# A change to a kernel

A Trainium2 kernel in raw Bass. Each change is traced through the code before it is run; then its result is given, and at the end why.

## The inputs

From the reference program:

~~~python
kernel_name = 'mk_cond_seq_d1_seqx_r2_d9c5c8'
~~~

The reference program's inputs, by name, type and shape:

~~~text
x: float32 [2, 2048, 512]
cond_1024: float32 [2, 512]
L0_cond_Wc: float32 [512, 3072]
L0_cond_bc: float32 [3072]
L0_cond_Wq: float32 [512, 512]
L0_cond_bq: float32 [512]
L0_cond_Wk: float32 [512, 512]
L0_cond_bk: float32 [512]
L0_cond_Wv: float32 [512, 512]
L0_cond_bv: float32 [512]
L0_cond_Wo: float32 [512, 512]
L0_cond_bo: float32 [512]
L0_cond_W1: float32 [512, 2048]
L0_cond_b1: float32 [2048]
L0_cond_W2: float32 [2048, 512]
L0_cond_b2: float32 [512]
~~~

## The kernel

This version passes the check below. Parts that the changes do not touch are left out, as marked.

~~~python
import concourse.bass as bass
from concourse import mybir
from contextlib import ExitStack
F32 = mybir.dt.float32
F32R = mybir.dt.float32r
ALU = mybir.AluOpType
ACT = mybir.ActivationFunctionType
AX = mybir.AxisListType
P = 128
B, S, H = 2, 2048, 512
NH = 16
DH = H // NH
# ... lines 13 to 15 left out
HPG = P // DH
G = NH // HPG
TOK = 512
TT = TOK // P
NBLK = B * S // TOK
BPB = S // TOK
NKT = S // P
# ... lines 23 to 28 left out
    def __init__(self, nc, ctx, name):
        self.parts = ctx.enter_context(nc.sbuf_tensor(f"{name}_parts", [P, KT, TOK], F32R))
        size = KT * TOK * 4
        self.plain = nc.alloc_sbuf_tensor_at(f"{name}_plain", [P, KT, TOK], F32, offset=nc.sbuf_base - size)
class Shared:
    def __init__(self, nc, ctx):
        def sb(name, shape):
            return ctx.enter_context(nc.sbuf_tensor(name, shape, F32))
        self.ident = sb("ident", [P, P])
        self.ones = sb("ones", [P, P])
# ... lines 39 to 43 left out
        self.q_parts = nc.dram_tensor("q_parts", [B * G, P, 2, S], F32, kind="Internal").ap()
        self.k_parts = nc.dram_tensor("k_parts", [B * G, P, 2, S], F32, kind="Internal").ap()
        self.v_rows = nc.dram_tensor("v_rows", [B * S, H], F32, kind="Internal").ap()
        self.inv_rows = nc.dram_tensor("inv_rows", [HPG, TOK], F32, kind="Internal").ap()
        self.y_cols = nc.dram_tensor("y_cols", [B * G, P, S], F32, kind="Internal").ap()
class Late:
    def __init__(self, nc, ctx):
        self.space = [Space(nc, ctx, f"late{n}") for n in range(3)]
        self.wo = ctx.enter_context(nc.sbuf_tensor("wo", [P, KT, H], F32))
def load_stacked(sp, dst, src, parts, group, tok, done):
    for r, part in enumerate(parts):
        sp.dma_start(dst[r * DH:(r + 1) * DH, :, :].bitcast(F32),
                     src[bass.ds(group, 1), :, part, tok:tok + TOK].rearrange("a (h c) n -> c (a h) n", c=DH)).then_inc(done, 16)
def project(nc, sh, x, c, Wc, bc, Wq, bq, Wk, bk, Wv, bv, b1, bo, b2):
    with ExitStack() as ctx:
        def sb(name, shape, dt=F32):
            return ctx.enter_context(nc.sbuf_tensor(name, shape, dt))
        def pb(name, shape):
            return ctx.enter_context(nc.psum_tensor(name, shape, F32))
        def sem(name):
            return ctx.enter_context(nc.semaphore(name))
# ... lines 65 to 110 left out
        PARTS = (0, 1, 3, 4, 2, 5)
# ... lines 112 to 188 left out
        def _(v):
# ... lines 190 to 236 left out
            def mod_columns(e, column, one):
                v.wait_ge(g_done, RESULTS[e] + 1)
                part = PARTS[e]
                for b in range(B):
                    last = v.tensor_tensor(sh.mod[:, b, column:column + KT], g_bank[:, :].rearrange("p (t b) -> p b t", t=H // 2)[:, b, 0:KT],
                                           sh.vecs[:, ROW_BC + part * KT:ROW_BC + (part + 1) * KT], ALU.add)
                if one:
                    after(last)
                    last = v.tensor_scalar(sh.mod[:, :, column:column + KT], sh.mod[:, :, column:column + KT], 1.0, None, ALU.add)
# ... lines 246 to 269 left out
            def body(k, i, q, has_next):
                if has_next:
                    norm(k + 1, i + q, 1 - q)
                split_qk(k, range(N_QK // 2))
                if has_next:
                    split_xm(k + 1, 1 - q)
                split_qk(k, range(N_QK // 2, N_QK))
# ... lines 277 to 286 left out
        def _(act):
            act.wait_ge(vecs_ready, 1)
            act.wait_ge(const_ready, 5)
            act.activation(c_silu[:, :, 0:B], sh.vecs[:, ROW_C:ROWS].rearrange("p (b s) -> p s b", s=KT), ACT.Silu).then_inc(silu_ready, 1)
            def take_rows(e):
# ... lines 292 to 294 left out
                act.activation(c_part[:, e % 2, :], c_bank[:, :], ACT.Copy).then_inc(c_taken, 1)
            def modulate(k, b, t0=0):
                for t in range(KT):
                    act.wait_ge(t_done, KT * k + t + 1)
                    act.wait_ge(xm_split, KT * k + t + 1)
                    act.activation(xm[:, t % 2, :], t_bank[t % 2][:, :], ACT.Identity,
                                   scale=sh.mod[:, bass.ds(b, 1), SCALE_MSA + t].rearrange("p a -> p (a)"),
                                   bias=sh.mod[:, bass.ds(b, 1), SHIFT_MSA + t].rearrange("p a -> p (a)")).then_inc(t_taken, 1)
# ... lines 303 to 314 left out
            def body(k, next_b, has_next):
# ... lines 316 to 326 left out
                for t in range(TT):
                    act.wait_ge(mm_done, 1 + PER_BLOCK * k + N_QK + t + 1)
                    act.wait_ge(v_stored[t % 2], 16 * (k * TT // 2 + t // 2) + 1)
                    act.activation(v_out[:, t % 2, :], mm_bank[(N_QK + t) % 4][:, :], ACT.Copy).then_inc(mm_taken, 1)
# ... lines 331 to 334 left out
            for i in range(0, NBLK // 2 - 1):
                for q in range(2):
                    body(2 * i + q, (2 * i + q + 1) // BPB, True)
            body(NBLK - 2, B - 1, True)
            body(NBLK - 1, 0, False)
        @block.tensor
        def _(pe):
            pe.wait_ge(rows_in, 16 * 6)
            pe.wait_ge(const_ready, 5)
            pe.transpose(c_bank[:, 0:ROWS], rows[:, :], sh.ident[0:ROWS, 0:ROWS]).then_inc(rows_t, 1)
            def part_rows(e):
# ... lines 346 to 348 left out
                for s in range(KT):
                    last = pe.matmul(c_bank[s * P // KT:(s + 1) * P // KT, :], c_silu[:, s, :], wc[:, e % 2, s, :], start=True, stop=True)
                last.then_inc(c_done, 1)
            def part_columns(e):
# ... lines 353 to 355 left out
                for t in range(KT):
                    last = pe.matmul(g_bank[:, t * B:(t + 1) * B], c_part[:, e % 2, t * P:(t + 1) * P], select[:, :], start=True, stop=True)
                last.then_inc(g_done, 1)
# ... lines 359 to 362 left out
            def transposes(k, q):
                pe.wait_ge(xn_ready, k + 1)
                for t in range(KT):
                    pe.wait_ge(t_taken, KT * k + t + 1)
                    for s in range(TT):
                        last = pe.transpose(t_bank[t % 2][:, s * P:(s + 1) * P], xb[:, q, s, t * P:(t + 1) * P], sh.ident[:, :])
                    last.then_inc(t_done, 1)
            def three(bank, hi_l, lo_l, hi_r, lo_r):
                for t in range(KT):
                    pe.matmul(bank, hi_l(t), hi_r(t), start=(t == 0), stop=False)
                    pe.matmul(bank, hi_l(t), lo_r(t), start=False, stop=False)
                    last = pe.matmul(bank, lo_l(t), hi_r(t), start=False, stop=(t == KT - 1))
                last.then_inc(mm_done, 1)
            def products(k, q, ms):
                for m in ms:
                    pe.wait_ge(mm_taken, PER_BLOCK * k + m + 1)
                    pe.wait_ge(w_split[m % 2 if m < N_QK else 2], 1)
                    bank = mm_bank[m % 4][:, :]
                    if m < N_QK:
                        n, g = m % 2, m // 2
                        three(bank, lambda t: w_hi[:, n, t, g * P:(g + 1) * P], lambda t: w_lo[:, n, t, g * P:(g + 1) * P],
                              lambda t: xm_hi[:, q, t, :], lambda t: xm_lo[:, q, t, :])
                    else:
                        s = m - N_QK
                        three(bank, lambda t: xm_hi[:, q, t, s * P:(s + 1) * P], lambda t: xm_lo[:, q, t, s * P:(s + 1) * P],
                              lambda t: w_hi[:, 2, t, :], lambda t: w_lo[:, 2, t, :])
            def body(k, q, has_next):
                pe.wait_ge(xm_split, 2 + KT * (k + 1))
                products(k, q, range(N_QK // 2))
                if has_next:
                    transposes(k + 1, 1 - q)
                products(k, q, range(N_QK // 2, PER_BLOCK))
# ... lines 395 to 403 left out
                    body(2 * i + q, q, True)
            body(NBLK - 2, 0, True)
            pe.wait_ge(xm_split, 2 + KT * NBLK)
            for m in range(PER_BLOCK):
                products(NBLK - 1, 1, (m,))
                for at, e in ROWS_AT:
                    if at == m:
                        part_rows(e)
                for at, e, b in RESULT_AT:
                    if at == m:
                        part_columns(e) if e < 4 else part_wide(e, b)
STACK = 3 * DH
Q_PARTS, K_PARTS = (0, 0, 1), (0, 1, 0)
# ... lines 417 to 425 stand in the diff
            return ctx.enter_context(nc.sbuf_tensor(name, shape, dt))
        def pb(name, shape):
            return ctx.enter_context(nc.psum_tensor(name, shape, F32))
        def sem(name):
            return ctx.enter_context(nc.semaphore(name))
        km_space, qm_space = [*sh.space[1:3], *late.space[0:2]], [sh.space[0], late.space[2]]
        km = [t.parts for t in km_space]
        ks = sb("ks", [STACK + 1, HPG, S], F32R)
        qm = [t.parts for t in qm_space]
        qs = [sb(f"qs{u}", [STACK + 1, HPG, TOK], F32R) for u in range(2)]
        vs = sb("vs", [P, NKT, P])
        probs = sb("probs", [P, RING, HPG, TOK])
        low_sum = sb("low_sum", [P, 4, 2, TOK])
        high_sum = sb("high_sum", [P, 2, 2, TOK])
# ... lines 440 to 453 stand in the diff
        qm_in = [sem(f"qm_in{u}") for u in range(2)]
        qs_in = [sem(f"qs_in{u}") for u in range(2)]
        row_in = [sem(f"row_in{u}") for u in range(2)]
# ... lines 457 to 485 stand in the diff
            def load_km(group, c):
                load_stacked(sp, km[c], sh.k_parts, K_PARTS, group, c * TOK, km_in[c])
# ... lines 488 to 816 stand in the diff
            return ctx.enter_context(nc.sbuf_tensor(name, shape, dt))
        def pb(name, shape):
            return ctx.enter_context(nc.psum_tensor(name, shape, F32))
        def sem(name):
            return ctx.enter_context(nc.semaphore(name))
        w1_raw = [t.plain for t in (*sh.space[1:3], *late.space[0:2])]
        w2_raw = sb("w2_raw", [P, MT, H])
        w1_hi, w1_lo = sb("w1_hi", [P, 2, KT, P], F32R), sb("w1_lo", [P, 2, KT, P], F32R)
        w2_hi, w2_lo = sb("w2_hi", [P, 2, H], F32R), sb("w2_lo", [P, 2, H], F32R)
        wo_hi, wo_lo = sb("wo_hi", [P, KT, H], F32R), sb("wo_lo", [P, KT, H], F32R)
        yb = sh.space[0].plain
        y_hi, y_lo = sb("y_hi", [P, KT, TOK], F32R), sb("y_lo", [P, KT, TOK], F32R)
# ... lines 829 to 837 left out
        acc_bank = [pb(f"acc_bank{t}", [P, H]) for t in range(TT)]
        up_bank = [pb(f"up_bank{n}", [P, TOK]) for n in range(2)]
        o_bank = pb("o_bank", [P, H])
        t_bank = pb("t_bank", [P, TOK])
        w2_in = [sem(f"w2_in{c}") for c in range(4)]
        y_in = [sem(f"y_in{g}") for g in range(G)]
# ... lines 844 to 858 left out
        def gate(b, which):
            return sh.gates[:, bass.ds(b, 1), which, :].rearrange("p a n -> p (a n)")
        @block.sync
        def _(sp):
            def load_y(k):
                group, tok = sp.snap(k // BPB * G), sp.snap(k % BPB * TOK)
                for g in range(G):
                    sp.dma_start(yb[:, g, :], sh.y_cols[bass.ds(group + g, 1), :, bass.ds(tok, TOK)].rearrange("a p n -> p (a n)")).then_inc(y_in[g], 16)
# ... lines 867 to 872 left out
            def body(k, i, q, load_next):
                if load_next:
                    sp.wait_ge(y_split, KT * (k + 2))
                    load_y(k + 2)
                for t in range(TT):
                    sp.wait_ge(out_ready, TT * k + t + 1)
                    sp.dma_start(out_blocks[k, t], xb[q][:, t, :]).then_inc(stored[q], 16)
                if load_next:
                    sp.wait_ge(stored[q], 16 * TT * (i + 1))
                    sp.dma_start(xb[q][:, :, :], x_blocks[k + 2]).then_inc(x_in[q], 16)
# ... lines 883 to 890 left out
        def _(pool):
            for s, n in ((wo_done, 1), (wo_taken, 1), (t_taken, 1), (xm_split, 4), (up_done, 2), (up_taken, 2),
                         (h_split, 2), (down_done, 2), (acc_taken, 4)):
                pool.sem_inc(s, n)
            for s in (x_in[0], *y_in):
                pool.sem_inc(s, 16)
            pool.memset(neg_half[:, :], -0.5).then_inc(half_ready, 1)
            pool.wait_ge(half_ready, 1)
            def bias_x(i, q, b, t):
                if t == 0:
                    pool.wait_ge(x_in[q], 16 * (i + 1))
                pool.tensor_tensor(xb[q][:, t, :], xb[q][:, t, :], gate(b, GBO), ALU.add).then_inc(x_biased, 1)
# ... lines 903 to 905 left out
            def bias_x1(k, q, b, t):
                if t == 0:
                    pool.wait_ge(xn_ready, k + 1)
                pool.tensor_tensor(xb[q][:, t, :], xb[q][:, t, :], gate(b, GB2), ALU.add).then_inc(x1_biased, 1)
# ... lines 910 to 916 left out
            def body(k, i, q, b, has_next):
                for j in range(MT):
                    n = MT * k + j
                    if has_next or j < MT - 2:
                        split_w1(n + 2, (j + 2) % MT)
                    if has_next or j < MT - 1:
                        split_w2(n + 1, (j + 1) % MT)
                    if has_next:
                        if 2 <= j < 2 + TT:
                            bias_x(i, 1 - q, b, j - 2)
                        if j == 8:
                            root(k + 1)
                        if 9 <= j < 9 + TT:
                            bias_x1(k + 1, 1 - q, b, j - 9)
# ... lines 931 to 946 left out
        def _(v):
# ... lines 948 to 963 left out
            def variance(k):
                v.wait_ge(norm_step, (TT + 1) * k + TT)
                v.sem_inc(stats_seen, 1)
                for t in range(TT):
                    last = v.bn_aggr(mv[:, t, :], stats[:, t, :])
# ... lines 969 to 971 left out
            def normalise(k, q):
                v.wait_ge(rstd_ready, k + 1)
                for t in range(TT):
                    last = v.tensor_scalar(xn[:, t, :], xb[q][:, t, :], mv[:, t, 0:1], rstd[:, t:t + 1], ALU.subtract, ALU.mult)
                last.then_inc(xn_ready, 1)
# ... lines 977 to 1064 left out
            def body(k, next_b, has_next):
                for j in range(MT):
                    gelu(MT * k + j, j)
                    if has_next and j == 0:
                        bias_y(k + 1)
                    if has_next and 10 <= j < 10 + KT:
                        modulate(k + 1, next_b, j - 10)
# ... lines 1072 to 1125 left out
            def body(k, has_next):
                for j in range(MT):
                    up(k, j)
                    if j:
                        down(k, j - 1)
                    if has_next and 3 <= j < 3 + TT:
                        project_out(k + 1, j - 3)
                    if has_next and 10 <= j < 10 + KT:
                        transposes(k + 1, j - 10)
                down(k, MT - 1)
# ... lines 1136 to 1147 left out
        sh = Shared(nc, ctx)
# ... lines 1149 to 1153 left out
def kernel(**inputs):
# ... lines 1155 to 1159 left out
    for name in _INS:
        a = np.ascontiguousarray(inputs[name])
        arrays[f"in_{name}"] = a
        args.append(nc.dram_tensor(f"in_{name}", a.shape, mybir.dt.from_np(a.dtype), kind="ExternalInput").ap())
# ... lines 1164 to 1167 left out
~~~

## The check

Each version is built for the chip and then run in the instruction-level simulator with its race detector on. The run must end, and the outputs must be finite and agree with the reference within bounds. A version can fail by a data race, a semaphore race, a deadlock, NaN or inf, wrong values, a read of memory that it has not written, or a refusal by the build. The simulator fills memory that was never written with NaN and refuses most reads of bytes that still belong to an earlier tile.

## Change 1, to the kernel above

~~~diff
--- before.py
+++ after.py
@@ -417,9 +417,43 @@
 N_IT = B * G * BPB
 N_MAX = BPB * HPG * TT
 CHUNK = TOK // P
-N_PAIR = NKT // 2
+N_SC = HPG * NKT
 N_TILES = N_IT * NKT
+N_BLOCKS = N_TILES // 2
+N_QUADS = N_TILES // 4
+QPI = NKT // 4
+LAST_QUAD = N_QUADS - QPI
 RING = 5
+LEAD, BEFORE = 12, 3
+def max_steps(i):
+    steps = [[("max", i + 1, n)] if i + 1 < N_IT else [] for n in range(LEAD, N_MAX)]
+    steps += [[("max", i + 2, n)] if i + 2 < N_IT else [] for n in range(LEAD)]
+    if i + 1 < N_IT:
+        steps[N_MAX - LEAD + BEFORE - 1].append(("row", i + 1))
+    return steps
+def due_quad(b):
+    return (b - 3) // 2 if b >= 3 and b % 2 == 1 else None
+class MaxRing:
+    BANKS = 4
+    def __init__(self):
+        uses = [("max", 0, n) for n in range(N_MAX)] + [("max", 1, n) for n in range(BEFORE)] + [("row", 0)]
+        uses += [("max", 1, n) for n in range(BEFORE, LEAD)]
+        for i in range(N_IT):
+            steps = max_steps(i)
+            for s in range(N_MAX):
+                uses += steps[s]
+                b, within = divmod(N_SC * i + s, 2 * HPG)
+                if within == 2 * HPG - 1 and due_quad(b) is not None and due_quad(b) <= LAST_QUAD:
+                    uses.append(("sum", due_quad(b)))
+        self.bank, self.count, self.free_after = {}, {}, {}
+        counts = {"vector": 0, "scalar": 0}
+        after = []
+        for at, use in enumerate(uses):
+            reader = "scalar" if use[0] == "sum" else "vector"
+            counts[reader] += 1
+            self.bank[use], self.count[use] = at % self.BANKS, counts[reader]
+            after.append((reader, counts[reader]))
+            self.free_after[use] = after[at - self.BANKS] if at >= self.BANKS else None
 def attend(nc, sh, late, x, Wo, W1):
     with ExitStack() as ctx:
         def sb(name, shape, dt=F32):
@@ -440,14 +474,14 @@
         part_max = sb("part_max", [P, 2, HPG * TT, BPB])
         neg_max = sb("neg_max", [P, HPG * TT])
         neg_max_row = sb("neg_max_row", [HPG * TT, P], F32R)
-        y_raw = sb("y_raw", [P, 2, TOK])
-        d_raw, inv = sb("d_raw", [P, TOK]), sb("inv", [P, TOK])
-        d_small, inv_small = sb("d_small", [P, HPG * TOK // P]), sb("inv_small", [P, HPG * TOK // P])
-        y_out = sb("y_out", [P, 2, TOK])
+        y_buf = sb("y_buf", [P, TOK])
+        d_raw, inv = sb("d_raw", [P, QPI, TOK]), sb("inv", [P, TOK])
+        d_small, d_total = sb("d_small", [P, QPI, HPG * TOK // P]), sb("d_total", [P, HPG * TOK // P])
+        inv_small = sb("inv_small", [P, HPG * TOK // P])
         s_bank = [pb(f"s_bank{n}", [P, TOK]) for n in range(3)]
         y_bank = pb("y_bank", [P, TOK])
-        d_bank = pb("d_bank", [P, TOK])
-        m_bank = [pb(f"m_bank{n}", [P, TOK]) for n in range(3)]
+        m_bank = [pb(f"m_bank{n}", [P, TOK]) for n in range(MaxRing.BANKS)]
+        ring = MaxRing()
         km_in = [sem(f"km_in{c}") for c in range(BPB)]
         ks_in = [sem(f"ks_in{c}") for c in range(BPB)]
         v_in = [sem(f"v_in{c}") for c in range(BPB)]
@@ -457,29 +491,19 @@
         ones_row = sem("ones_row")
         s_done, p_done, av_done, d_done = sem("s_done"), sem("p_done"), sem("av_done"), sem("d_done")
         low_ready, high_step, last_low_ready = sem("low_ready"), sem("high_step"), sem("last_low_ready")
-        LAST = N_TILES // 4 - NKT // 4
-        def lows(c, n):
-            return (low_ready, 2 * c + n) if c < LAST else (last_low_ready, 2 * (c - LAST) + n)
         y_taken, d_taken, y_normed, inv_ready = sem("y_taken"), sem("d_taken"), sem("y_normed"), sem("inv_ready")
-        d_moved, small_ready, inv_stored, inv_in = sem("d_moved"), sem("small_ready"), sem("inv_stored"), sem("inv_in")
-        y_stored = [sem(f"y_stored{u}") for u in range(2)]
+        d_moved, d_summed, small_ready = sem("d_moved"), sem("d_summed"), sem("small_ready")
+        inv_stored, inv_in, y_stored = sem("inv_stored"), sem("inv_in"), sem("y_stored")
         m_done, m_taken, neg_ready = sem("m_done"), sem("m_taken"), sem("neg_ready")
         wo_in, next_in = sem("wo_in"), sem("next_in")
-        LEAD = 12
-        N_QUAD, N_SC = N_PAIR // 2, HPG * NKT
-        M_USES = N_MAX + 1
-        BEFORE = 3
-        def place(i, n):
-            return n + (1 if n >= BEFORE or (isinstance(i, int) and i == 0) else 0)
-        def place_transposed(i):
-            return 0 if isinstance(i, int) and i == N_IT - 1 else BEFORE
-        def max_done(i, n):
-            return M_USES * i + place(i, n)
-        def transposed_done(i):
-            return M_USES * (i + 1) + place_transposed(i)
-        TAKEN = 3
-        def before(at):
-            return 2 if at < 2 else 3
+        def low_heads(c):
+            return slice(0, 2) if c % 2 == 0 else slice(2, 4)
+        def high_heads(c):
+            return slice(2, 4) if c % 2 == 0 else slice(0, 2)
+        def lows(c, n):
+            return (low_ready, 2 * c + n) if c < LAST_QUAD else (last_low_ready, 2 * (c - LAST_QUAD) + n)
+        def low_slot_free(c, half):
+            return c - 1 + half if c % 2 == 0 else c - 1
         block = ctx.enter_context(nc.Block())
         @block.sync
         def _(sp):
@@ -488,329 +512,329 @@
             def load_ks(group, c):
                 load_stacked(sp, ks[:, :, c * TOK:(c + 1) * TOK], sh.k_parts, K_PARTS, group, c * TOK, ks_in[c])
             def load_v(group, c):
-                row, col = sp.snap(group // G * S + c * TOK), sp.snap(group % G * P)
+                row, col = group // G * S + c * TOK, group % G * P
                 sp.dma_start(vs[:, c * CHUNK:(c + 1) * CHUNK, :],
-                             sh.v_rows[bass.ds(row, TOK), bass.ds(col, P)].rearrange("(t p) n -> p t n", p=P)).then_inc(v_in[c], 16)
-            def load_qm(group, qt):
-                u = qt % 2
-                load_stacked(sp, qm[u], sh.q_parts, Q_PARTS, group, qt * TOK, qm_in[u])
-            def load_qs(group, qt):
-                u = qt % 2
-                load_stacked(sp, qs[u], sh.q_parts, Q_PARTS, group, qt * TOK, qs_in[u])
-            def load_row(u):
-                sp.dma_start(qs[u][STACK:STACK + 1, :, :].rearrange("a h n -> a (h n)").bitcast(F32),
-                             neg_max_row[:, :].bitcast(F32)).then_inc(row_in[u], 16)
-            def iteration(group, qt, last_group):
-                i = BPB * group + qt
-                following = [(group + (qt + d) // BPB, (qt + d) % BPB) for d in (1, 2)]
-                there = [not (last_group and qt + d >= BPB) for d in (1, 2)]
-                if there[1]:
-                    sp.wait_ge(m_done, max_done(i, N_MAX - 1))
-                    load_qm(*following[1])
-                if there[0]:
-                    sp.wait_ge(s_done, 1 + N_SC * i)
-                    load_qs(*following[0])
+                             sh.v_rows[row:row + TOK, col:col + P].rearrange("(t p) n -> p t n", p=P)).then_inc(v_in[c], 16)
+            def load_qm(i):
+                load_stacked(sp, qm[i % 2], sh.q_parts, Q_PARTS, i // BPB, i % BPB * TOK, qm_in[i % 2])
+            def load_qs(i):
+                load_stacked(sp, qs[i % 2], sh.q_parts, Q_PARTS, i // BPB, i % BPB * TOK, qs_in[i % 2])
+            def load_row(i):
+                sp.wait_ge(m_taken, ring.count["row", i])
+                sp.dma_start(qs[i % 2][STACK:STACK + 1, :, :].rearrange("a h n -> a (h n)").bitcast(F32),
+                             neg_max_row[:, :].bitcast(F32)).then_inc(row_in[i % 2], 16)
+            def iteration(i):
+                group, qt = i // BPB, i % BPB
+                more_groups = group + 1 < B * G
+                if i + 2 < N_IT:
+                    sp.wait_ge(m_done, ring.count["max", i, N_MAX - 1])
+                    load_qm(i + 2)
+                if i + 1 < N_IT:
+                    if i:
+                        sp.wait_ge(s_done, N_SC * i)
+                    load_qs(i + 1)
                 for c in range(BPB - 1 if qt == BPB - 1 else BPB):
-                    if qt == BPB - 2 and not last_group:
-                        sp.wait_ge(m_done, max_done(i + 1, HPG * TT * (c + 1) - 1))
+                    if qt == BPB - 2 and more_groups:
+                        sp.wait_ge(m_done, ring.count["max", i + 1, HPG * TT * (c + 1) - 1])
                         load_km(group + 1, c)
-                    if qt == BPB - 1 and not last_group:
-                        sp.wait_ge(s_done, 1 + N_SC * i + HPG * CHUNK * (c + 1))
+                    if qt == BPB - 1 and more_groups:
+                        sp.wait_ge(s_done, N_SC * i + HPG * CHUNK * (c + 1))
                         load_ks(group + 1, c)
-                        sp.wait_ge(av_done, 4 + NKT * i + CHUNK * (c + 1))
+                        sp.wait_ge(av_done, NKT * i + CHUNK * (c + 1))
                         load_v(group + 1, c)
-                if there[0]:
-                    sp.wait_ge(m_taken, TAKEN + transposed_done(i + 1))
-                    load_row((qt + 1) % 2)
-                if qt == BPB - 1 and not last_group:
+                if i + 1 < N_IT:
+                    load_row(i + 1)
+                if qt == BPB - 1 and more_groups:
                     c = BPB - 1
-                    sp.wait_ge(s_done, 1 + N_SC * (i + 1))
+                    sp.wait_ge(s_done, N_SC * (i + 1))
                     load_ks(group + 1, c)
-                    sp.wait_ge(av_done, 4 + NKT * (i + 1))
+                    sp.wait_ge(av_done, NKT * (i + 1))
                     load_v(group + 1, c)
             for c in (2, 3):
                 load_km(0, c)
-            load_qm(0, 1)
-            load_qs(0, 0)
+            load_qm(1)
+            load_qs(0)
             for c in range(BPB):
                 load_ks(0, c)
                 load_v(0, c)
             sp.dma_start(late.wo[:, :, :], Wo.rearrange("(t p) n -> p t n", p=P)).then_inc(wo_in, 16)
-            sp.wait_ge(m_taken, TAKEN + transposed_done(0))
             load_row(0)
-            for group in range(0, B * G - 1):
-                for qt in range(BPB):
-                    iteration(group, qt, False)
-            for qt in range(BPB - 1):
-                iteration(B * G - 1, qt, True)
-            sp.wait_ge(m_done, max_done(N_IT - 1, N_MAX - 1))
+            for i in range(N_IT - 1):
+                iteration(i)
+            sp.wait_ge(m_done, ring.count["max", N_IT - 1, N_MAX - 1])
             for c in range(BPB):
                 cols = slice(c * MLP // 4, (c + 1) * MLP // 4)
                 sp.dma_start(km_space[c].plain[:, :, :], W1[:, cols].rearrange("(t p) n -> p t n", p=P)).then_inc(next_in, 16)
-            sp.wait_ge(y_stored[0], 1 + 16 * ((G - 1) * BPB // 2 + 1))
+            sp.wait_ge(y_stored, 16 * ((G - 1) * BPB + 1))
             sp.dma_start(qm_space[0].plain[:, :, :], sh.y_cols[0:G, :, 0:TOK].rearrange("g p n -> p g n")).then_inc(next_in, 16)
             sp.dma_start(qm_space[1].plain[:, :, :], x[0, 0:TOK, :].rearrange("(t p) d -> p t d", p=P)).then_inc(next_in, 16)
-            iteration(B * G - 1, BPB - 1, True)
             sp.wait_ge(next_in, 16 * (BPB + 2))
             sp.wait_ge(wo_in, 16)
-            for u in range(2):
-                sp.wait_ge(y_stored[u], 1 + 16 * N_IT // 2)
+            sp.wait_ge(y_stored, 16 * N_IT)
         @block.gpsimd
         def _(pool):
-            for s, n in ((s_done, 1), (p_done, 2), (av_done, 4), (d_done, 2), (y_taken, 1),
-                         (d_taken, 1), (y_normed, 2), (m_taken, TAKEN), (d_moved, 1), (inv_stored, 1), (inv_in, 1),
-                         (y_stored[0], 1), (y_stored[1], 1)):
-                pool.sem_inc(s, n)
             for s in (km_in[0], km_in[1], qm_in[0]):
                 pool.sem_inc(s, 16 * 3)
             pool.memset(ks[STACK:STACK + 1, :, :].bitcast(F32), 1.0).then_inc(ones_row, 1)
             def low(c, half):
                 first = 4 * c + 2 * half
-                pool.wait_ge(d_done, c + 1)
-                pool.wait_ge(p_done, 2 + HPG * (first + 1) + 2)
-                pool.tensor_tensor(low_sum[:, (2 * c + half) % 4, :, :], probs[:, first % RING, 0:2, :],
-                                   probs[:, (first + 1) % RING, 0:2, :], ALU.add).then_inc(low_ready, 1)
+                hs = low_heads(c)
+                if c >= 2:
+                    pool.wait_ge(d_done, low_slot_free(c, half))
+                pool.wait_ge(p_done, HPG * (first + 1) + hs.stop)
+                pool.tensor_tensor(low_sum[:, (2 * c + half) % 4, :, :], probs[:, first % RING, hs, :],
+                                   probs[:, (first + 1) % RING, hs, :], ALU.add).then_inc(low_ready, 1)
             def high_first(c):
-                pool.wait_ge(d_done, c + 1)
-                pool.wait_ge(p_done, 2 + HPG * (4 * c + 2))
-                pool.tensor_tensor(high_sum[:, c % 2, :, :], probs[:, 4 * c % RING, 2:4, :],
-                                   probs[:, (4 * c + 1) % RING, 2:4, :], ALU.add).then_inc(high_step, 1)
+                hs = high_heads(c)
+                if c >= 2:
+                    pool.wait_ge(d_done, c - 1)
+                pool.wait_ge(p_done, HPG * (4 * c + 1) + hs.stop)
+                pool.tensor_tensor(high_sum[:, c % 2, :, :], probs[:, 4 * c % RING, hs, :],
+                                   probs[:, (4 * c + 1) % RING, hs, :], ALU.add).then_inc(high_step, 1)
             def high_more(c, r):
-                pool.wait_ge(p_done, 2 + HPG * (4 * c + r + 1))
+                hs = high_heads(c)
+                pool.wait_ge(p_done, HPG * (4 * c + r) + hs.stop)
                 pool.wait_ge(high_step, 3 * c + r - 1)
                 pool.tensor_tensor(high_sum[:, c % 2, :, :], high_sum[:, c % 2, :, :],
-                                   probs[:, (4 * c + r) % RING, 2:4, :], ALU.add).then_inc(high_step, 1)
-            for c in range(N_TILES // 4):
-                with_low = c < LAST
-                if with_low:
+                                   probs[:, (4 * c + r) % RING, hs, :], ALU.add).then_inc(high_step, 1)
+            for c in range(N_QUADS):
+                if c < LAST_QUAD:
                     low(c, 0)
                 high_first(c)
                 high_more(c, 2)
-                if with_low:
+                high_more(c, 3)
+                if c < LAST_QUAD:
                     low(c, 1)
-                high_more(c, 3)
         @block.scalar
         def _(act):
-            def take_y(i, u):
-                act.wait_ge(av_done, 4 + NKT * (i + 1))
-                act.wait_ge(y_normed, i + 1)
-                act.activation(y_raw[:, u, :], y_bank[:, :], ACT.Copy).then_inc(y_taken, 1)
-            def take_sums(i):
-                act.wait_ge(d_done, 2 + N_QUAD * (i + 1))
-                act.wait_ge(d_moved, 16 * i + 1)
-                act.activation(d_raw[:, :], d_bank[:, :], ACT.Copy).then_inc(d_taken, 1)
+            def take_y(i):
+                act.wait_ge(av_done, NKT * (i + 1))
+                if i:
+                    act.wait_ge(y_stored, 16 * i)
+                act.activation(y_buf[:, :], y_bank[:, :], ACT.Copy).then_inc(y_taken, 1)
+            def take_sum(c):
+                act.wait_ge(d_done, c + 1)
+                if c >= QPI and c % QPI == 0:
+                    act.wait_ge(d_moved, 16 * c)
+                act.activation(d_raw[:, c % QPI, :], m_bank[ring.bank["sum", c]][:, :], ACT.Copy).then_inc(d_taken, 1)
+            def take_last_sums():
+                act.wait_ge(d_done, N_QUADS)
+                act.wait_ge(d_moved, 16 * LAST_QUAD)
+                act.activation(d_raw[:, 0, :], m_bank[ring.bank["sum", LAST_QUAD]][:, :], ACT.Copy).then_inc(d_taken, 1)
             def move_sums(i):
-                act.wait_ge(d_taken, 1 + i + 1)
-                act.dma_start(d_small[:, :], d_raw[0:P:DH, :]).then_inc(d_moved, 16)
+                act.wait_ge(d_taken, QPI * (i + 1))
+                if i:
+                    act.wait_ge(small_ready, i)
+                for q in range(QPI):
+                    act.dma_start(d_small[:, q, :], d_raw[0:P:DH, q, :]).then_inc(d_moved, 16)
             def store_inv(i):
                 act.wait_ge(small_ready, i + 1)
-                act.wait_ge(inv_in, 16 * i + 1)
+                if i:
+                    act.wait_ge(inv_in, 16 * i)
                 act.dma_start(sh.inv_rows, inv_small[:, :]).then_inc(inv_stored, 16)
             def load_inv(i):
-                act.wait_ge(inv_stored, 16 * (i + 1) + 1)
-                act.wait_ge(y_normed, 2 + i)
+                act.wait_ge(inv_stored, 16 * (i + 1))
+                if i:
+                    act.wait_ge(y_normed, i)
                 act.dma_start(inv[:, :], sh.inv_rows.rearrange("h (a n) -> h a n", a=1).broadcast_to([HPG, DH, TOK])).then_inc(inv_in, 16)
-            def store_y(i, u):
-                group, tok = act.snap(i // BPB), act.snap(i % BPB * TOK)
-                act.wait_ge(y_normed, 2 + i + 1)
-                act.dma_start(sh.y_cols[bass.ds(group, 1), :, bass.ds(tok, TOK)].rearrange("a p n -> p (a n)"),
-                              y_out[:, u, :]).then_inc(y_stored[u], 16)
+            def store_y(i):
+                group, tok = i // BPB, i % BPB * TOK
+                act.wait_ge(y_normed, i + 1)
+                act.dma_start(sh.y_cols[group, :, tok:tok + TOK], y_buf[:, :]).then_inc(y_stored, 16)
             def slot_free(tile):
                 c, r = tile // 4, tile % 4
-                act.wait_ge(av_done, 4 + tile + 1)
-                act.wait_ge(*lows(c, 1 + r // 2))
-                act.wait_ge(high_step, 3 * c + max(r, 1))
-            def body(i, u, has_prev):
+                act.wait_ge(av_done, tile + 1)
+                if r != 1:
+                    act.wait_ge(*lows(c, 1 + r // 2))
+                    act.wait_ge(high_step, 3 * c + max(r, 1))
+            for i in range(N_IT):
                 for t in range(NKT):
+                    tile = NKT * i + t
+                    if t == 2 and i:
+                        take_y(i - 1)
+                    if tile >= 8 and tile % 4 == 0 and (tile - 8) // 4 < LAST_QUAD:
+                        take_sum((tile - 8) // 4)
                     for h in range(HPG):
-                        act.wait_ge(s_done, 1 + N_SC * i + HPG * t + h + 1)
-                        if h == 0 and NKT * i + t >= RING:
-                            slot_free(NKT * i + t - RING)
-                        act.activation(probs[:, (NKT * i + t) % RING, h, :], s_bank[(HPG * t + h) % 3][:, :], ACT.Exp).then_inc(p_done, 1)
-                    if t == 2 and has_prev:
-                        take_y(i - 1, 1 - u)
-                    if t == 4 and has_prev:
-                        take_sums(i - 1)
-                    if t == 5 and has_prev:
-                        move_sums(i - 1)
-                    if t == 8 and has_prev:
-                        store_inv(i - 1)
-                    if t == 10 and has_prev:
-                        load_inv(i - 1)
-                    if t == 14 and has_prev:
-                        store_y(i - 1, 1 - u)
-            body(0, 0, False)
-            for j in range(0, N_IT // 2 - 2):
-                body(2 * j + 1, 1, True)
-                body(2 * j + 2, 0, True)
-            for i in range(N_IT - 3, N_IT):
-                body(i, i % 2, True)
-            take_y(N_IT - 1, 1)
-            take_sums(N_IT - 1)
-            store_y(N_IT - 1, 1)
+                        act.wait_ge(s_done, HPG * tile + h + 1)
+                        if h == 0 and tile >= RING:
+                            slot_free(tile - RING)
+                        act.activation(probs[:, tile % RING, h, :], s_bank[(HPG * tile + h) % 3][:, :], ACT.Exp).then_inc(p_done, 1)
+                    if i:
+                        if t == 5:
+                            move_sums(i - 1)
+                        if t == 8:
+                            store_inv(i - 1)
+                        if t == 10:
+                            load_inv(i - 1)
+                        if t == 14:
+                            store_y(i - 1)
+            take_y(N_IT - 1)
+            take_last_sums()
+            store_y(N_IT - 1)
         @block.vector
         def _(v):
-            def maximum(i, u, n):
+            def maximum(i, n):
                 c, hs = n // (HPG * TT), n % (HPG * TT)
-                v.wait_ge(m_done, max_done(i, n))
-                v.tensor_reduce(part_max[:, u, hs, c:c + 1], m_bank[place(i, n) % 3][:, :], AX.X, ALU.max).then_inc(m_taken, 1)
-            def negative(i, u):
-                v.wait_ge(m_taken, TAKEN + max_done(i, N_MAX - 1))
-                v.tensor_reduce(neg_max[:, :], part_max[:, u, :, :], AX.X, ALU.max, negate=True).then_inc(neg_ready, 1)
-            def as_row(i, row_before=None):
-                v.wait_ge(m_done, transposed_done(i))
-                if row_before is not None:
-                    v.wait_ge(*row_before)
-                v.tensor_copy(neg_max_row[:, :], m_bank[place_transposed(i) % 3][0:HPG * TT, 0:P]).then_inc(m_taken, 1)
+                v.wait_ge(m_done, ring.count["max", i, n])
+                v.tensor_reduce(part_max[:, i % 2, hs, c:c + 1], m_bank[ring.bank["max", i, n]][:, :], AX.X, ALU.max).then_inc(m_taken, 1)
+            def negative(i):
+                v.wait_ge(m_taken, ring.count["max", i, N_MAX - 1])
+                v.tensor_reduce(neg_max[:, :], part_max[:, i % 2, :, :], AX.X, ALU.max, negate=True).then_inc(neg_ready, 1)
+            def as_row(i):
+                v.wait_ge(m_done, ring.count["row", i])
+                if i:
+                    v.wait_ge(row_in[(i - 1) % 2], 16 * ((i - 1) // 2 + 1))
+                v.tensor_copy(neg_max_row[:, :], m_bank[ring.bank["row", i]][0:HPG * TT, 0:P]).then_inc(m_taken, 1)
             INVERT_AT, NORMALISE_AT = 40, 59
             QUARTER = TOK // 4
             def invert_small(i):
-                v.wait_ge(d_moved, 16 * (i + 1) + 1)
-                v.wait_ge(inv_stored, 16 * i + 1)
-                v.reciprocal(inv_small[:, :], d_small[:, :]).then_inc(small_ready, 1)
+                v.wait_ge(d_moved, 16 * QPI * (i + 1))
+                v.tensor_reduce(d_total[:, :], d_small[:, :, :].rearrange("p q a -> p a q"), AX.X, ALU.add).then_inc(d_summed, 1)
+                v.wait_ge(d_summed, i + 1)
+                if i:
+                    v.wait_ge(inv_stored, 16 * i)
+                v.reciprocal(inv_small[:, :], d_total[:, :]).then_inc(small_ready, 1)
             def invert_last(n):
-                if n == 0:
-                    v.wait_ge(d_taken, 1 + N_IT)
+                v.wait_ge(d_taken, LAST_QUAD + 1)
                 s = slice(n * QUARTER, (n + 1) * QUARTER)
-                v.reciprocal(inv[:, s], d_raw[:, s]).then_inc(inv_ready, 1)
-            def normalise(i, u, inv_there):
-                v.wait_ge(y_taken, 1 + i + 1)
-                v.wait_ge(y_stored[u], 16 * (i // 2) + 1)
+                v.reciprocal(inv[:, s], d_raw[:, 0, s]).then_inc(inv_ready, 1)
+            def normalise(i, inv_there):
+                v.wait_ge(y_taken, i + 1)
                 v.wait_ge(*inv_there)
-                v.tensor_tensor(y_out[:, u, :], y_raw[:, u, :], inv[:, :], ALU.mult).then_inc(y_normed, 1)
-            def body(i, u, has_prev, ahead):
-                for n in range(LEAD, N_MAX):
-                    if ahead >= 1:
-                        maximum(i + 1, 1 - u, n)
-                    if has_prev and n == INVERT_AT:
-                        invert_small(i - 1)
-                    if has_prev and n == NORMALISE_AT:
-                        normalise(i - 1, 1 - u, (inv_in, 16 * i + 1))
-                if ahead >= 1:
-                    negative(i + 1, 1 - u)
-                if ahead >= 2:
-                    for n in range(BEFORE):
-                        maximum(i + 2, u, n)
-                if ahead >= 1:
-                    as_row(i + 1, (row_in[u], 16 * (i // 2 + 1)))
-                if ahead >= 2:
-                    for n in range(BEFORE, LEAD):
-                        maximum(i + 2, u, n)
+                v.tensor_tensor(y_buf[:, :], y_buf[:, :], inv[:, :], ALU.mult).then_inc(y_normed, 1)
+            def last_low(c, half):
+                first = 4 * c + 2 * half
+                hs = low_heads(c)
+                v.wait_ge(d_done, low_slot_free(c, half))
+                v.wait_ge(p_done, HPG * (first + 1) + hs.stop)
+                v.tensor_tensor(low_sum[:, (2 * c + half) % 4, :, :], probs[:, first % RING, hs, :],
+                                probs[:, (first + 1) % RING, hs, :], ALU.add).then_inc(last_low_ready, 1)
             for n in range(N_MAX):
-                maximum(0, 0, n)
-            negative(0, 0)
+                maximum(0, n)
+            negative(0)
             for n in range(BEFORE):
-                maximum(1, 1, n)
+                maximum(1, n)
             as_row(0)
             for n in range(BEFORE, LEAD):
-                maximum(1, 1, n)
-            body(0, 0, False, 2)
-            for j in range(0, N_IT // 2 - 2):
-                body(2 * j + 1, 1, True, 2)
-                body(2 * j + 2, 0, True, 2)
-            for i in range(N_IT - 3, N_IT - 1):
-                body(i, i % 2, True, N_IT - 1 - i)
-            def last_low(c, half):
-                first = 4 * c + 2 * half
-                v.wait_ge(d_done, c + 1)
-                v.wait_ge(p_done, 2 + HPG * (first + 1) + 2)
-                v.tensor_tensor(low_sum[:, (2 * c + half) % 4, :, :], probs[:, first % RING, 0:2, :],
-                                probs[:, (first + 1) % RING, 0:2, :], ALU.add).then_inc(last_low_ready, 1)
-            for q in range(N_QUAD):
+                maximum(1, n)
+            for i in range(N_IT - 1):
+                for n in range(LEAD, N_MAX):
+                    maximum(i + 1, n)
+                    if i and n == INVERT_AT:
+                        invert_small(i - 1)
+                    if i and n == NORMALISE_AT:
+                        normalise(i - 1, (inv_in, 16 * i))
+                negative(i + 1)
+                if i + 2 < N_IT:
+                    for n in range(BEFORE):
+                        maximum(i + 2, n)
+                as_row(i + 1)
+                if i + 2 < N_IT:
+                    for n in range(BEFORE, LEAD):
+                        maximum(i + 2, n)
+            for q in range(QPI):
                 for half in range(2):
-                    last_low(LAST + q, half)
+                    last_low(LAST_QUAD + q, half)
                 if q == 1:
                     invert_small(N_IT - 2)
                 if q == 2:
-                    normalise(N_IT - 2, 0, (inv_in, 16 * (N_IT - 1) + 1))
+                    normalise(N_IT - 2, (inv_in, 16 * (N_IT - 1)))
             for n in range(4):
                 invert_last(n)
-            normalise(N_IT - 1, 1, (inv_ready, 4))
+            normalise(N_IT - 1, (inv_ready, 4))
         @block.tensor
         def _(pe):
-            def max_product(i, u, n):
+            def bank_free(use):
+                after = ring.free_after[use]
+                if after is not None:
+                    pe.wait_ge({"vector": m_taken, "scalar": d_taken}[after[0]], after[1])
+            def max_product(i, n):
                 c, h, s = n // (HPG * TT), n // TT % HPG, n % TT
                 if n == 0:
-                    pe.wait_ge(qm_in[u], 16 * 3 * (i // 2 + 1))
+                    pe.wait_ge(qm_in[i % 2], 16 * 3 * (i // 2 + 1))
                 if n % (HPG * TT) == 0:
                     pe.wait_ge(km_in[c], 16 * 3 * (i // BPB + 1))
-                pe.wait_ge(m_taken, TAKEN + max_done(i, n) - before(place(i, n)))
-                pe.matmul(m_bank[place(i, n) % 3][:, :], qm[u][0:STACK, h, s * P:(s + 1) * P], km[c][0:STACK, h, :],
+                bank_free(("max", i, n))
+                pe.matmul(m_bank[ring.bank["max", i, n]][:, :], qm[i % 2][0:STACK, h, s * P:(s + 1) * P], km[c][0:STACK, h, :],
                           start=True, stop=True).then_inc(m_done, 1)
             def max_transpose(i):
                 pe.wait_ge(neg_ready, i + 1)
-                pe.wait_ge(m_taken, TAKEN + transposed_done(i) - before(place_transposed(i)))
-                pe.transpose(m_bank[place_transposed(i) % 3][0:HPG * TT, 0:P], neg_max[:, :], sh.ident[:, :]).then_inc(m_done, 1)
-            def scores(i, u, t, h):
+                bank_free(("row", i))
+                pe.transpose(m_bank[ring.bank["row", i]][0:HPG * TT, 0:P], neg_max[:, :], sh.ident[:, :]).then_inc(m_done, 1)
+            def scores(i, t, h):
                 if h == 0 and t % CHUNK == 0:
                     pe.wait_ge(ks_in[t // CHUNK], 16 * 3 * (i // BPB + 1))
-                n = HPG * t + h
-                pe.wait_ge(p_done, 2 + N_SC * i + n + 1 - (1 if n == 0 else 3))
-                pe.matmul(s_bank[n % 3][:, :], ks[:, h, t * P:(t + 1) * P], qs[u][:, h, :], start=True, stop=True).then_inc(s_done, 1)
+                n = N_SC * i + HPG * t + h
+                if n >= 3:
+                    pe.wait_ge(p_done, n - 2)
+                pe.matmul(s_bank[n % 3][:, :], ks[:, h, t * P:(t + 1) * P], qs[i % 2][:, h, :], start=True, stop=True).then_inc(s_done, 1)
             def times_v(tile):
                 i, t = tile // NKT, tile % NKT
                 if t % CHUNK == 0:
                     pe.wait_ge(v_in[t // CHUNK], 16 * (i // BPB + 1))
-                if t == 0:
-                    pe.wait_ge(y_taken, i + 1)
-                pe.wait_ge(p_done, 2 + HPG * (tile + 1))
+                if t == 0 and i:
+                    pe.wait_ge(y_taken, i)
+                pe.wait_ge(p_done, HPG * (tile + 1))
                 for h in range(HPG):
                     last = pe.matmul(y_bank[h * DH:(h + 1) * DH, :], vs[:, t, h * DH:(h + 1) * DH], probs[:, tile % RING, h, :],
                                      start=(t == 0), stop=(t == NKT - 1))
                 last.then_inc(av_done, 1)
+            def add_up(c, h, part, start, stop):
+                bank = m_bank[ring.bank["sum", min(c, LAST_QUAD)]]
+                return pe.matmul(bank[h * DH:(h + 1) * DH, :], sh.ones[:, 0:DH], part, start=start, stop=stop)
             def sums(c):
-                i, q = c // N_QUAD, c % N_QUAD
-                if q == 0:
-                    pe.wait_ge(d_taken, i + 1)
-                pe.wait_ge(*lows(c, 2))
+                if c <= LAST_QUAD:
+                    bank_free(("sum", c))
+                first, final = c <= LAST_QUAD, c < LAST_QUAD or c == N_QUADS - 1
+                pe.wait_ge(*lows(c, 1 if c % 2 == 0 else 2))
                 pe.wait_ge(high_step, 3 * c + 3)
-                for h in range(2):
-                    pe.matmul(d_bank[h * DH:(h + 1) * DH, :], sh.ones[:, 0:DH], low_sum[:, 2 * c % 4, h, :],
-                              start=(q == 0), stop=False)
-                for h in range(2, HPG):
-                    pe.matmul(d_bank[h * DH:(h + 1) * DH, :], sh.ones[:, 0:DH], high_sum[:, c % 2, h - 2, :],
-                              start=(q == 0), stop=(q == N_QUAD - 1))
-                for h in range(2):
-                    last = pe.matmul(d_bank[h * DH:(h + 1) * DH, :], sh.ones[:, 0:DH], low_sum[:, (2 * c + 1) % 4, h, :],
-                                     start=False, stop=(q == N_QUAD - 1))
+                if c % 2 == 0:
+                    for h in range(2):
+                        add_up(c, h, low_sum[:, 2 * c % 4, h, :], first, final)
+                    for h in range(2, 4):
+                        last = add_up(c, h, high_sum[:, c % 2, h - 2, :], first, final)
+                else:
+                    for h in range(2):
+                        add_up(c, h, low_sum[:, (2 * c - 1) % 4, h, :], first, False)
+                    for h in range(2, 4):
+                        add_up(c, h, low_sum[:, 2 * c % 4, h - 2, :], first, False)
+                    for h in range(2):
+                        add_up(c, h, high_sum[:, c % 2, h, :], False, final)
+                    for h in range(2, 4):
+                        last = add_up(c, h, low_sum[:, (2 * c + 1) % 4, h - 2, :], False, final)
                 last.then_inc(d_done, 1)
-            def max_step(i, u, s):
-                n = LEAD + s
-                if n < N_MAX:
-                    if i + 1 < N_IT:
-                        max_product(i + 1, 1 - u, n)
-                elif i + 2 < N_IT:
-                    max_product(i + 2, u, n - N_MAX)
-                if n == N_MAX + BEFORE - 1 and i + 1 < N_IT:
-                    max_transpose(i + 1)
-            def block_end(b):
-                if b >= 1:
-                    times_v(2 * b - 2)
-                    times_v(2 * b - 1)
-                if b >= 3 and b % 2 == 1:
-                    sums((b - 3) // 2)
-            def body(i, u):
-                pe.wait_ge(qs_in[u], 16 * 3 * (i // 2 + 1))
-                pe.wait_ge(row_in[u], 16 * (i // 2 + 1))
+            def max_step(step):
+                for use in step:
+                    if use[0] == "max":
+                        max_product(*use[1:])
+                    else:
+                        max_transpose(*use[1:])
+            for n in range(N_MAX):
+                max_product(0, n)
+            for n in range(BEFORE):
+                max_product(1, n)
+            max_transpose(0)
+            for n in range(BEFORE, LEAD):
+                max_product(1, n)
+            pe.wait_ge(ones_row, 1)
+            for i in range(N_IT):
+                steps = max_steps(i)
+                pe.wait_ge(qs_in[i % 2], 16 * 3 * (i // 2 + 1))
+                pe.wait_ge(row_in[i % 2], 16 * (i // 2 + 1))
                 for t in range(NKT):
                     for h in range(HPG):
-                        scores(i, u, t, h)
-                        max_step(i, u, HPG * t + h)
+                        scores(i, t, h)
+                        max_step(steps[HPG * t + h])
                     if t % 2 == 1:
-                        block_end((NKT * i + t) // 2)
-            for n in range(N_MAX):
-                max_product(0, 0, n)
-            for n in range(BEFORE):
-                max_product(1, 1, n)
-            max_transpose(0)
-            for n in range(BEFORE, LEAD):
-                max_product(1, 1, n)
-            pe.wait_ge(ones_row, 1)
-            for i in range(N_IT):
-                body(i, i % 2)
+                        b = (NKT * i + t) // 2
+                        if b:
+                            times_v(2 * b - 2)
+                            times_v(2 * b - 1)
+                        if due_quad(b) is not None:
+                            sums(due_quad(b))
             times_v(N_TILES - 2)
             times_v(N_TILES - 1)
-            sums(N_TILES // 4 - 1)
+            sums(N_QUADS - 1)
 def feed_forward(nc, sh, late, x, W2, out):
     with ExitStack() as ctx:
         def sb(name, shape, dt=F32):
~~~

### Trace

1. Hunks in order.
- Constants: `N_SC`, `N_QUADS`, `QPI`, `LAST_QUAD`, `LEAD` and `BEFORE` become module-level. `max_steps`, `due_quad` and `MaxRing` are new, and `N_PAIR` goes.
- Buffers: `y_raw`/`y_out` become `y_buf`, `d_raw` gains a `QPI` dimension, `d_small` likewise, and `d_total` is new. PSUM: `d_bank` goes and `m_bank` has four banks.
- Semaphores: `d_summed` is new, `y_stored` becomes one. The `sem_inc` presets go except on `km_in[0]`, `km_in[1]`, `qm_in[0]`.
- sync: loops over plain `i`, counts from `ring`.
- gpsimd: the low and high heads swap by parity of `c`.
- scalar: one sum is taken per quad, four moves per iteration.
- vector: `d_total` reduction, in-place normalise, `last_low` moved.
- tensor: `bank_free`, `add_up`, `sums` split by parity.

2. Numbers: N_IT=32, N_MAX=N_SC=64, N_TILES=512, N_QUADS=128, QPI=4, LAST_QUAD=124. `max_steps` has 52+12=64 entries, with the row at index 54, just after `("max", i+2, 2)`. At i=30 only the row is there; at i=31 all entries are empty.

3. Does the ring list follow the PE's order? Prologue: max 0 (64), max 1 (0..2), row 0, max 1 (3..11), the same in both. Per step, the PE issues `max_step(steps[HPG * t + h])`, then at odd t `sums(due_quad(b))`. The ring appends the sum at `within == 7`, which is odd t, h=3. Quad 124 falls at b=251, in i=31, where no max follows; 125, 126 and 127 share its bank through `min(c, LAST_QUAD)`. The lists agree.

4. Vector order: maximum(i+1, 12..63), negative, three of i+2, `as_row`, the other nine. This is the ring's vector order, so `m_done` and `m_taken` reach the same counts. `d_taken` counts sums in order. Each bank's previous use is four back, and `bank_free` waits for its reader, vector or scalar. PSUM: 3+1+4 = 8 banks, as before, and no bank is read while the PE writes it.

5. Head bookkeeping in `sums`. Even c: heads 0,1 from `low_sum[2c%4]` (tiles 0,1), heads 2,3 from the high sum over four tiles. Odd c: `low_sum[(2c-1)%4]` is half 1 of c-1 for heads 0,1; both halves of c give heads 2,3; the high sum gives heads 0,1. Over a pair, every head gets eight tiles once. Iterations begin at 4i, even, so no pair crosses.

6. Start flags: each head starts once in its own 32 partitions (for odd c, heads 0,1 with the carried half and heads 2,3 with half 0). The Trainium skill's PSUM page has `first_mm` clear only the bank times written quadrants, so heads sharing the bank do not disturb one another. Quads 125 to 127 have `first` False and continue 124's sum.

7. Is a low slot overwritten early? Slot (2c+half)%4 was last used by c-2. Even c: half 0 was read by sums(c-2), d_done c-1; half 1 by sums(c-1), d_done c. `c - 1 + half` gives exactly those. Odd c: sums(c-2) read both, c-1. High: `d_done, c - 1`. The first two quads need no wait.

8. `p_done` counts: tile T, heads below stop is 4T+stop, as written. Does `if r != 1` in `slot_free` lose a reader? Tile 4c+1 is read by low(c,0) and high_first(c). Act frees tile 4c first, waiting `lows(c, 1)` and high_step 3c+1, which cover both. Tile 4c+2 waits lows(c,2), 3c+2; tile 4c+3 waits 3c+3. The preceding act wait covers the gap.

9. Cycles. low(c,1), c even, waits for sums(c-1), issued after tile 4c+3's scores. Its result is first needed to free tile 4c+2 for tile 4c+7. No cycle. `take_sum(c)` stands before tile 4c+8's exps; sums(c) is issued after tile 4c+7's scores, whose exps act has already done. A max reusing the sum's bank waits on `d_taken`, and act needs no later score to reach it.

10. Division chain, iteration i. Act takes sum 4i-1 at tile 16i+4, moves at t=5, and vector reduces after n=40 (PE step 28, tile 7). Act stores at t=8, loads at t=10; vector normalises after n=59 (step 47, t=11); act stores y at t=14. Each wait looks back.

11. Reuse in that chain. `d_small` is rewritten after `small_ready, i`; `d_raw` at c%4==0 after d_moved 16c, all earlier moves; `inv_small` after `inv_stored, 16 * i`; `inv` after `y_normed, i`. `d_total` is read after `d_summed`, and rewritten after `d_moved`, whose moves follow `small_ready, i`. The four moves share a semaphore, but the vector waits for all 64, and the next set starts after `small_ready`, so the shared-semaphore hazard on the DMA page does not arise.

12. `y_buf`: act copies after `y_stored, 16 * i`, vector multiplies after `y_taken`, act stores after `y_normed`. Only one store is in flight, so sync's 16*13 does mean stores 0 to 12 landed, covering i=0,4,8,12.

13. Tail. last_low(125,1) reads tiles 502,503; then invert_small(30) needs the move after tile 501, with take_sum(123) at tile 500. last_low(126,1) needs d_done 126 (b=253, tiles 506,507), while freeing tile 502 for 507 needs only lows(125,2). normalise(30) follows load_inv after tile 506; store_y(30) is after tile 510. take_last_sums waits d_moved 1984 and raises d_taken to 125, which `invert_last` awaits. No cycle.

14. sync: `load_qs(i+1)` waits s_done 64i, so i-1's reads are over. In iteration(31) nothing would be loaded, so `range(N_IT - 1)` omits nothing. `load_v` for c=2 waits av_done 16i+12, issued at local block 6; the row load follows within i. The last chunk's v waits for block 0 of i+1, well before tile 12 needs it.

15. Removed presets: p_done, s_done, av_done, d_done, y and inverse offsets vanish from every printed wait, with `if i` on first trips. `qm_in[0]`, `km_in[0]`, `km_in[1]` keep their 48. No wait keeps an old offset.

16. Operands. `d_small[:, q, :]` from `d_raw[0:P:DH, q, :]` is 128×16 from 4×512, the same count and shapes as before with a different row stride. The reduce reads `p a q` along the free axis, legal for the vector. Pool touches only SBUF.

17. Space: old 4+4+2+2 KiB+128 bytes, new 2+8+2 KiB+384 bytes: 256 bytes more per partition. Lines of `Shared` are left out, so the total cannot be formed; growth is small.

18. Weighing: no fault was found. The riskiest new access is the PE's reuse of a `m_bank` that held a sum, closed by `pe.wait_ge({"vector": m_taken, "scalar": d_taken}[after[0]], after[1])`. Remaining doubt lies in the space total and the reshaping DMA with strided rows. The forecast is that the version passes.

Verdict before the run: it passes the check (chance of passing: 87 in 100).

### Result

The version passed the check.

## Why change 1 passed

A near version failed with a data race:

~~~text
RaceCondition: Single-core race (core 0)
WRITE(low_sum) without proper synchronization with prior op READ(low_sum) which is PE instruction #1543, but this WRITE is only synchronized with PE instructions through #1533.
Prior Instruction I-16682 :  PE Matmult wait:S[high_step]>=6 out=[dt.float32@m_bank2_set:[[512, 32], [1, 512]]] in=[dt.float32@low_sum_set+1024:[[4096, 128], [1, 512]], dt.float32@ones_set:[[128, 128], [1, 32]]] start_tensor_calc=True stop_tensor_calc=False tile_size=(128, 32) tile_position=(0, 0) 
[cut]
~~~

From that version to this one:

~~~diff
--- before.py
+++ after.py
@@ -504,5 +504,5 @@
             return (low_ready, 2 * c + n) if c < LAST_QUAD else (last_low_ready, 2 * (c - LAST_QUAD) + n)
         def low_slot_free(c, half):
-            return c - 2 + half if c % 2 == 0 else c - 1
+            return c - 1 + half if c % 2 == 0 else c - 1
         block = ctx.enter_context(nc.Block())
         @block.sync
~~~

The easiest place to break is the reuse of the four `low_sum` slots, because `sums` no longer reads an even quad's two low halves together. For odd c it reads the half carried from the quad before, `low_sum[:, (2 * c - 1) % 4, h, :]`. Half 1 of an even quad c-2 is therefore read by sums(c-1). `return c - 1 + half if c % 2 == 0 else c - 1` makes low(c,1) wait for `d_done` c, which counts that reader.

The near version waited for c-1 there. Its message fits c=1 and c=2: `wait:S[high_step]>=6` is 3c+3 with c=1, and `low_sum_set+1024` is slot 1, so the reader is sums(1), head 0. The writer is not named; likely it is low(2,1), whose slot is 5 % 4 = 1. It waited for `d_done` 1, sums(0), where 2 is needed.

Likely #1533 is the last score matmul of tile 11, known to Pool through high_more(2,3)'s `p_done` 48; one max product and eight `times_v` matmuls then lead to #1543. The rule, a write ordered after the slot's last read, comes from the message; the slot arithmetic comes from the code. Half 0 at c=2 was covered in the near version by `take_sum(0)` standing before tile 8's exps.

The trace in hindsight. The forecast was right. Step 7 decided it: it found that even half 1 is read by sums(c-1) and matched `c - 1 + half` to it.

Step 2, "At i=30 only the row is there": true of index 54, false if read of the whole list. `max_steps(30)` holds 52 entries for max 31 (n 12 to 63) as well as the row; only the last 12 steps lack max products.

Step 13, "needs only lows(125,2)": false. `slot_free(502)` also waits `av_done` 503 and `high_step` 377.

Neither touches the outcome. The pass settles the build doubts in steps 16 to 18: the space total, which rested on left-out lines of `Shared`, and the strided DMA in the simulator. The chip was not run.

To carry over. When a change moves the read of a buffered half to a later consumer, recompute for each slot and parity which consumer reads it last, and check that the refill's wait counts that one.
